# A change to a kernel

A Trainium2 kernel in raw Bass. Each change is traced through the code before it is run; then its result is given, and at the end why.

## The inputs

From the reference program:

~~~python
kernel_name = 'mk_decoder_postln_d1_seqx_r4_e0d5b6'
~~~

The reference program's inputs, by name, type and shape:

~~~text
x: float32 [2, 1024, 256]
ctx_1024: float32 [2, 77, 256]
mask_BxSxS2_ik1: int32 [2, 1024, 77]
L0_attn_Wq: float32 [256, 256]
L0_attn_Wk: float32 [256, 256]
L0_attn_Wv: float32 [256, 256]
L0_xattn_Wq: float32 [256, 256]
L0_xattn_bq: float32 [256]
L0_xattn_Wk: float32 [256, 256]
L0_xattn_bk: float32 [256]
L0_xattn_Wv: float32 [256, 256]
L0_xattn_bv: float32 [256]
L0_xattn_Wo: float32 [256, 256]
L0_xattn_bo: float32 [256]
L0_ffn_Wg: float32 [256, 8]
L0_ffn_bg: float32 [8]
L0_ffn_W1: float32 [8, 256, 512]
L0_ffn_b1: float32 [8, 512]
L0_ffn_W2: float32 [8, 512, 256]
L0_ffn_b2: float32 [8, 256]
L0_ffn_gamma: float32 [256]
L0_ffn_beta: float32 [256]
~~~

## The kernel

This version passes the check below. Parts that the changes do not touch are left out, as marked.

~~~python
from contextlib import ExitStack
import concourse.bass as bass
from concourse import mybir
ALU = mybir.AluOpType
ACT = mybir.ActivationFunctionType
AX_X = mybir.AxisListType.X
F32 = mybir.dt.float32
BF16 = mybir.dt.bfloat16
I32 = mybir.dt.int32
U32 = mybir.dt.uint32
P = 128
B, S, D = 2, 1024, 256
H, HD = 16, 16
SC = 77
NE, F = 8, 512
NT = B * S // P
C2 = D // P
TG = B * S // 512
# ... lines 19 to 30 left out
SR = 4
FAR = 3
HALF = H // 2
VC = -(-HALF * SC // P)
VROWS = [min(P, HALF * SC - c * P) for c in range(VC)]
# ... lines 36 to 44 left out
MAXROW = 96
KROWS = 98
# ... lines 47 to 56 left out
HT = NT // 2
# ... lines 58 to 60 left out
XB, YB = 8, 6
# ... lines 62 to 65 left out
def build(nc, t):
    with ExitStack() as ctx:
        def sb(name, shape, dt=F32):
            return ctx.enter_context(nc.sbuf_tensor(name, shape, dt))
        def sem(name):
            return ctx.enter_context(nc.semaphore(name))
        bank = [ctx.enter_context(nc.psum_tensor(f"bank{i}", [P, 512], F32)) for i in range(4, 8)]
        quad = ctx.enter_context(nc.psum_tensor("quad", [P, 4, 512], F32))
        bank = [quad[:, i, :] for i in range(4)] + [b[:, :] for b in bank]
# ... lines 75 to 80 left out
        ident = sb("ident", [P, P])
# ... lines 82 to 85 left out
        before = sb("before", [P, P])
# ... lines 87 to 91 left out
        x2T = wqkv[:, 0:2, :, :].rearrange("p a c d -> p (a c d)").rearrange("p (c q) -> p c q", c=C2)
        xres = sb("xres", [P, NT, D])
# ... lines 94 to 102 left out
        ctxT = context.enter_context(nc.sbuf_tensor("ctxT", [P, C2, B * SC], F32))
# ... lines 104 to 112 left out
        ranked = sb("ranked", [P, HT + 1, NE])
# ... lines 114 to 126 left out
        vbd = sb("vbd", [P, B, 2, VC, P])
# ... lines 128 to 173 left out
        sc2 = sb2("sc2", [P, SR, H, SC])
        max2 = sb2("max2", [P, SR, H])
        sum2 = sb2("sum2", [P, SR, H])
        inv2 = sb2("inv2", [P, SR, H])
        pT = sb2("pT", [P, 2, VC, 512])
# ... lines 179 to 190 left out
        yg = sb("yg", [P, HT, 2, D])
        loaded = {n: sem(n) for n in ("const_loaded", "soon_loaded", "late_loaded")}
        w_loaded = [sem(f"w_loaded{i}") for i in range(3)]
        xT_loaded = [sem(f"xT_loaded{i}") for i in range(TG)]
# ... lines 195 to 202 left out
        scores_ready, probs_ready, probs_used = map(sem, ("scores_ready", "probs_ready", "probs_used"))
        o_copied, o_turned, o_recip, o_normed = map(sem, ("o_copied", "o_turned", "o_recip", "o_normed"))
        out_stored = sem("out_stored")
# ... lines 206 to 211 stand in the diff
        s2_ready, s2_taken, s2_max, s2_shifted, p2_exp = map(sem, ("s2_ready", "s2_taken", "s2_max", "s2_shifted", "p2_exp"))
        s2_summed, s2_recip, p2_done, p2_turned, pT_done = map(sem, ("s2_summed", "s2_recip", "p2_done", "p2_turned", "pT_done"))
        o2_ready, o2T_done = sem("o2_ready"), sem("o2T_done")
        y2_ready, y2_done = sem("y2_ready"), sem("y2_done")
        x2_done, x2_turned, x2T_done, xrow_done, xlow_done = map(sem, ("x2_done", "x2_turned", "x2T_done", "xrow_done", "xlow_done"))
# ... lines 217 to 226 left out
        chosen_done, ranks_ready, ranks_taken, row_done, tab_done = map(sem, ("chosen_done", "ranks_ready", "ranks_taken", "row_done", "tab_done"))
# ... lines 228 to 232 left out
        yg_loaded = [sem(f"yg_loaded{i}") for i in range(HT // 2)]
        dest_done = sem("dest_done")
        mixed, normed = sem("mixed"), sem("normed")
# ... lines 236 to 247 stand in the diff
        SPREAD1 = [5 + j // 2 if j < HT else 1 + j for j in range(2 * HT)]
        JOBS = [(g, w, half) for b in range(B) for half in range(2) for g in (2 * b, 2 * b + 1) for w in (0, 1)]
        QK_JOBS, V_JOBS, EARLY_JOBS = 4 * TG, 2 * TG, 8
        QK_BANK = [(4, 5, 0, 1)[n % 4] if n < EARLY_JOBS else 7 for n in range(QK_JOBS)]
# ... lines 252 to 254 left out
        V_BANK = [6 + m % 2 for m in range(V_JOBS)]
# ... lines 256 to 264 left out
        def _(sp):
# ... lines 266 to 269 left out
            for g in range(2):
                load_input(g)
                if g == 0:
                    for i, n in enumerate(("wk", "wv")):
                        sp.dma_start(w_in[n][:, :, :], t[n + "T"].rearrange("(c p) n -> p c n", p=P)).then_inc(w_loaded[i + 1], 16)
                    sp.dma_start(ident[:, :], t["ident"]).then_inc(loaded["const_loaded"], 16)
# ... lines 276 to 388 left out
        def _(pe):
            def project(n, c):
# ... lines 391 to 397 left out
                mm = pe.matmul(bank[QK_BANK[n]], w_in[("wq", "wk")[w]][:, c, half * P:half * P + P], xT[:, c, g * 512:g * 512 + 512],
# ... lines 399 to 401 left out
            def project_v(m, steps):
# ... lines 403 to 413 left out
                for step in steps:
                    i, c = step // C2, step % C2
                    tok = g * 512 + (2 * pair + i) * P
                    mm = pe.matmul(bank[V_BANK[m]][:, i * D:(i + 1) * D], xT[:, c, tok:tok + P], w_in["wv"][:, c, :],
# ... lines 418 to 420 left out
            def project_k2(half):
# ... lines 422 to 424 left out
                for c in range(C2):
                    mm = pe.matmul(bank[6][:, half * B * SC:(half + 1) * B * SC], w_in["cwk"][:, c, half * P:half * P + P], ctxT[:, c, :],
# ... lines 427 to 429 left out
            def project_v2(b):
                for c in range(C2):
                    mm = pe.matmul(bank[7][0:SC, b * D:(b + 1) * D], ctxT[:, c, b * SC:(b + 1) * SC], w_in["cwv"][:, c, :],
# ... lines 433 to 435 left out
            def max_pair(u, k, p, halves=(0, 1)):
# ... lines 437 to 440 left out
                for e in halves:
                    mm = pe.matmul(bank[2 * (p % 2) + e], q, kstack[slot][0:MAXROW, j, e * 512:e * 512 + 512],
# ... lines 443 to 454 left out
            def scores(u, k, i):
                slot, half, kt, j = unit_slot(k), k % 2, i // 4, i % 4
                pe.wait_ge(probs_ready, u * STEPS + i + 1)
                mm = pe.matmul(bank[4 + i % 2], kstack[slot][0:KROWS, j, kt * P:kt * P + P],
# ... lines 459 to 494 left out
            def turn_x1(g):
# ... lines 496 to 501 left out
                elif g > 1:
                    pe.wait_ge(y2_done, g * 4 - 4)
                for c in range(C2):
                    for i in range(4):
                        tr = pe.transpose(bank[X1_BANK[g] + c][:, i * P:i * P + P], x1[:, i, c * P:c * P + P], ident[:, :])
                    tr.then_inc(x1_turned, 1)
            def project_q2(g, half):
                if half == 0:
                    pe.wait_ge(x1T_done, g * 2 + 2)
                for c in range(C2):
                    mm = pe.matmul(bank[Q2_BANK[g] + half], w_in["cwq"][:, c, half * P:half * P + P], x1T[:, c, :], start=(c == 0), stop=(c == C2 - 1))
                mm.then_inc(q2_ready, 1)
            def scores2(n, half):
                g, i = n // 4, n % 4
                if i == 0:
                    pe.wait_ge(q2_done, g * 2 + half + 1)
                if half == 0:
                    if n:
                        pe.wait_ge(s2_taken, n)
                    if n in SCORED:
# ... lines 522 to 528 stand in the diff
                                   kbd[:, g // 2, half, 4 * (e % 2):4 * (e % 2) + 4, :].rearrange("p h s -> p (h s)"),
                                   start=True, stop=True)
# ... lines 531 to 537 stand in the diff
                        pe.wait_ge(pT_done, m - 1)
                    for k, (half, c) in enumerate(chunks):
                        flat = sc2[:, n % SR, half * HALF:(half + 1) * HALF, :].rearrange("p h s -> p (h s)")
                        tr = pe.transpose(bank[4 + m % 2][0:VROWS[c], k * P:k * P + P], flat[:, c * P:c * P + VROWS[c]], ident[:, :])
# ... lines 542 to 562 stand in the diff
                    for c in range(C2):
                        mm = pe.matmul(bank[6 + i // 2][:, (i % 2) * D:(i % 2 + 1) * D], o2T[:, c, i * P:i * P + P], w_in["cwo"][:, c, :],
                                       start=(c == 0), stop=(c == C2 - 1))
                    mm.then_inc(y2_ready, 1)
# ... lines 567 to 575 stand in the diff
                    pe.wait_ge(x2_done, NT)
                    pe.wait_ge(tab_done, 1)
                    pe.wait_ge(s2_taken, NT)
                else:
                    pe.wait_ge(x2T_done, 2 * TG - 1)
                for i in range(4):
                    tr = pe.transpose(bank[3][:, i * P:i * P + P], xres[:, NT - 4 + i, c * P:c * P + P], ident[:, :])
                tr.then_inc(x2_turned, 1)
            def logits2(g):
                pe.wait_ge(x2T_done, 2 * g + 2)
                if g == TG - 2:
                    pe.wait_ge(s2_taken, NT)
                elif g:
                    pe.wait_ge(logits_taken, g)
                for i in range(4):
                    for c in range(C2):
                        mm = pe.matmul(LOGITS[g][:, i * NE:(i + 1) * NE], x2T[:, c, i * P:(i + 1) * P], wg[:, c, :],
                                       start=(c == 0), stop=(c == C2 - 1))
                mm.then_inc(logits_ready, 1)
            def rank(g):
                h = g // 2
                pe.wait_ge(chosen_done, g + 1)
                if h:
                    pe.wait_ge(logits_taken, TG)
                if g == 0:
                    pe.wait_ge(constants_done, 2)
                for i in range(4):
                    n = 4 * (g % 2) + i
                    pe.matmul(RANKS[h][:, n, :], before16[:, :], chosen[:, 4 * g + i, :], start=(n == 0), stop=True, skip_group_check=True)
                    later = chosen[:, 4 * g + i:4 * g + i + 1, :].to_broadcast([P, HT - n, NE])
                    mm = pe.matmul(RANKS[h][:, n + 1:HT + 1, :], ones16[:, :], later, start=(n == 0), stop=True, skip_group_check=True)
                mm.then_inc(ranks_ready, 1)
# ... lines 608 to 613 left out
            def turn_out(u):
# ... lines 615 to 617 left out
                for qt in range(4):
                    tr = pe.transpose(bank[7][:, qt * P:qt * P + P], outT[:, qt * P:qt * P + P], ident[:, :])
                tr.then_inc(o_turned, 1)
            def unit(it, k, last):
# ... lines 622 to 641 left out
                for m in range(KT):
# ... lines 643 to 660 left out
                    if last and k == 3:
# ... lines 662 to 667 left out
                        elif m in START2:
                            for half in range(2):
                                scores2(START2.index(m), half)
# ... lines 671 to 681 left out
            for n in range(NT):
                g, i = n // 4, n % 4
                def next_scores(half):
                    if n + FAR < NT:
                        scores2(n + FAR, half)
                if i == 1 and g < TG - 1:
# ... lines 688 to 705 stand in the diff
                    pe.wait_ge(xbT_done, m - 1)
                else:
                    pe.wait_ge(pT_done, 3 * NT - 1 + m)
                for c in range(4):
                    tr = pe.transpose(bank[4 + m % 2].bitcast(BF16)[:, c * P:(c + 1) * P], xb[:, m % XB, c * P:(c + 1) * P], ident16[:, :])
                tr.then_inc(xb_turned, 1)
            def hidden(m):
# ... lines 713 to 715 left out
                if m == 0:
                    pe.wait_ge(w_loaded_all, 32)
                    pe.wait_ge(s2_taken, NT)
# ... lines 719 to 723 left out
                for fc in range(FC):
                    terms = [(half, part, c) for c in range(C2) for half, part in ((0, 0), (0, 1), (1, 0))]
                    for k, (half, part, c) in enumerate(terms):
                        mm = pe.matmul(bank[m % 3][:, fc * P:(fc + 1) * P], w1[:, bass.ds(e, 1), half, c, fc * P:(fc + 1) * P].rearrange("p o f -> p (o f)"),
                                       xbT[:, m % 3, 2 * part + c, :], start=(k == 0), stop=(k == len(terms) - 1))
                mm.then_inc(h_ready, 1)
                return e
            def output(m, e):
# ... lines 732 to 734 left out
                else:
                    pe.wait_ge(y2_done, NT)
                terms = [(a, half, fc) for fc in range(FC) for a, half in ((hh, 0), (hl, 0), (hh, 1))]
                for k, (a, half, fc) in enumerate(terms):
# ... lines 739 to 745 stand in the diff
            project_o2(TG - 1)
            turn_block(2)
            experts.append(hidden(1))
            for m in range(BLOCKS):
# ... lines 750 to 756 left out
                elif m == 2:
                    logits2(TG - 1)
                elif m == 4:
                    rank(2)
                    rank(3)
        @block.vector
        def _(dve):
            def split_rest(n):
# ... lines 765 to 767 left out
                dve.tensor_tensor(rest[:, n % 2, :], bank[QK_BANK[n]], parts[:, n % RING, 0, :], ALU.subtract).then_inc(rest_done, 1)
# ... lines 769 to 771 left out
            def split_low(n):
                dve.wait_ge(mid_done, n + 1)
                dve.tensor_tensor(parts[:, n % RING, 2, :], rest[:, n % 2, :], parts[:, n % RING, 1, :], ALU.subtract).then_inc(parts_done, 1)
# ... lines 775 to 816 left out
            def link(ins):
                dve.wait_ge(chain, mark(ins))
            roots = [0]
            MEAN, VAR, RSTD, T0, T1, ROOT = range(6)
            def start_moments(lo, hi):
                row = [lnv[:, i, lo:hi] for i in range(8)]
                me, ve, mo, vo = (stats[:, lo:hi, i] for i in (1, 2, 4, 5))
                dve.tensor_tensor(row[T1], ve, vo, ALU.add).then_inc(chain, 1)
                dve.tensor_tensor(row[MEAN], me, mo, ALU.add).then_inc(chain, 1)
                links[0] += 2
                link(dve.tensor_tensor(row[T0], me, mo, ALU.subtract))
                dve.tensor_scalar(row[MEAN], row[MEAN], 0.5, None, ALU.mult).then_inc(chain, 1)
                dve.tensor_tensor(row[T0], row[T0], row[T0], ALU.mult).then_inc(chain, 1)
                links[0] += 2
                link(dve.tensor_scalar(row[T1], row[T1], 1.0 / D, EPS, ALU.mult, ALU.add))
                dve.scalar_tensor_tensor(row[VAR], row[T0], 0.25, row[T1], ALU.mult, ALU.add).then_inc(root_wanted, 1)
            def root_moments(lo, hi):
                row = [lnv[:, i, lo:hi] for i in range(8)]
                roots[0] += 1
                dve.wait_ge(root_done, roots[0])
                link(dve.tensor_tensor(row[T0], row[ROOT], row[ROOT], ALU.mult))
                link(dve.scalar_tensor_tensor(row[T0], row[T0], -0.5, row[VAR], ALU.mult, ALU.mult))
                link(dve.scalar_tensor_tensor(row[RSTD], row[T0], 1.5, row[ROOT], ALU.add, ALU.mult))
# ... lines 840 to 842 left out
            def add_attention(tiles):
                marks = {}
                for n in list(tiles) + [None]:
# ... lines 846 to 849 left out
                    for m in [m for m in marks if n is None or m < n]:
                        dve.wait_ge(chain, marks.pop(m))
                        bn = dve.bn_stats(stats[:, m, :], xres[:, m, :])
                return bn
            attn_v = attn[:, :, :, :, :].rearrange("p (b g) (f h) q c -> p b h q g f c", b=B, h=2)
            def norm_tile(out, n, src=xres):
                return dve.tensor_scalar(out, src[:, bass.ds(n, 1), :].rearrange("p o d -> p (o d)"),
                                         lnv[:, MEAN, bass.ds(n, 1)], lnv[:, RSTD, bass.ds(n, 1)], ALU.subtract, ALU.mult)
            def norm_x1(g):
                if g:
                    dve.wait_ge(x1_turned, g * 2)
                    dve.wait_ge(x1b_done, 4 * g)
                for i in range(4):
                    n = g * 4 + i
                    dve.tensor_scalar(x1[:, i, :], xres[:, n, :], lnv[:, MEAN, n:n + 1], lnv[:, RSTD, n:n + 1],
                                      ALU.subtract, ALU.mult).then_inc(x1_done, 1)
            def take(n):
                dve.wait_ge(s2_ready, n + 1)
                if n >= SR:
                    dve.wait_ge(p2_turned, 3 * (n - SR) + 3)
                dve.tensor_tensor(sc2[:, n % SR, :, :].rearrange("p (e h) s -> p e h s", e=4),
                                  quad[:, :, 0:4 * SC].rearrange("p e (h s) -> p e h s", s=SC),
                                  cap[:, n:n + 1, :].rearrange("p o (u s) -> p o u s", u=1).to_broadcast([P, 4, 4, SC]),
                                  ALU.min).then_inc(s2_taken, 1)
                dve.wait_ge(s2_taken, n + 1)
                dve.tensor_reduce(max2[:, n % SR, :], sc2[:, n % SR, :, :], AX_X, ALU.max).then_inc(s2_max, 1)
            def sum_probs(n):
                dve.wait_ge(p2_exp, n + 1)
# ... lines 878 to 883 stand in the diff
                    n = 4 * g + i
                    if i < 4:
                        dve.wait_ge(y2_ready, (n | 1) + 1)
                        dve.tensor_tensor(xres[:, n, :], bank[6 + i // 2][:, (i % 2) * D:(i % 2 + 1) * D], xres[:, n, :], ALU.add).then_inc(y2_done, 1)
                    if i:
                        dve.wait_ge(y2_done, n)
                        bn = dve.bn_stats(stats[:, n - 1, :], xres[:, n - 1, :])
                return bn
            def norm_x2(g):
                for n in range(4 * g, 4 * g + 4):
                    dve.tensor_scalar(xres[:, n, :], xres[:, n, :], lnv[:, MEAN, n:n + 1], lnv[:, RSTD, n:n + 1],
                                      ALU.subtract, ALU.mult).then_inc(x2_done, 1)
            def top_two(g):
                tiles = slice(4 * g, 4 * g + 4)
                dve.wait_ge(logits_ready, g + 1)
                dve.tensor_tensor(logits[:, tiles, :], LOGITS[g].rearrange("p (n e) -> p n e", e=NE),
                                  bg[:, :].rearrange("p (o e) -> p o e", o=1).to_broadcast([P, 4, NE]), ALU.add).then_inc(logits_taken, 1)
                dve.wait_ge(logits_taken, g + 1)
                for n in range(4 * g, 4 * g + 4):
                    mx = dve.max(top[:, n, :], logits[:, n, :])
                link(mx)
                for n in range(4 * g, 4 * g + 4):
                    mx = dve.max_index(topi[:, n, :], top[:, n, :], logits[:, n, :])
                link(mx)
                link(dve.tensor_copy(topf[:, tiles, :], topi[:, tiles, :]))
                for j in range(2):
                    pk = dve.tensor_tensor(pick[:, j, tiles, :], iota[:, 0:NE].rearrange("p (o e) -> p o e", o=1).to_broadcast([P, 4, NE]),
                                           topf[:, tiles, j:j + 1].to_broadcast([P, 4, NE]), ALU.is_equal)
                link(pk)
                dve.tensor_tensor(chosen[:, tiles, :], pick[:, 0, tiles, :], pick[:, 1, tiles, :], ALU.add).then_inc(chosen_done, 1)
                dve.tensor_copy(tag[:, tiles, 0], slots[:, tiles])
                dve.tensor_copy(tag[:, tiles, 1], topf[:, tiles, 0])
            def place(h):
                tiles = slice(HT * h, HT * h + HT)
                count, ends, starts = (blocks[:, i, :] for i in range(3))
                total = ranked[:, HT, :]
                dve.wait_ge(ranks_ready, 2 * h + 2)
                dve.tensor_copy(ranked[:, :, :], RANKS[h]).then_inc(ranks_taken, 1)
                dve.wait_ge(ranks_taken, h + 1)
                link(dve.tensor_tensor(fill[:, :, :], total.rearrange("p (e o) -> p e o", o=1).to_broadcast([P, NE, 8]),
                                       efull[:, :].rearrange("p (o j) -> p o j", o=1).to_broadcast([P, NE, 8]), ALU.is_gt))
                link(dve.tensor_reduce(count, fill[:, :, :], AX_X, ALU.add))
                link(dve.tensor_tensor(fill[:, :, :], upto[:, :, :], count.rearrange("p (o e) -> p o e", o=1).to_broadcast([P, NE, NE]), ALU.mult))
                link(dve.tensor_reduce(ends, fill[:, :, :], AX_X, ALU.add))
                link(dve.tensor_tensor(starts, ends, count, ALU.subtract))
                link(dve.scalar_tensor_tensor(spot[:, :, :], starts.rearrange("p (o e) -> p o e", o=1).to_broadcast([P, HT, NE]), float(P),
                                              ranked[:, 0:HT, :], ALU.mult, ALU.add))
                for j in range(2):
                    ml = dve.tensor_tensor(spots[:, j, :, :], pick[:, j, tiles, :], spot[:, :, :], ALU.mult)
                link(ml)
                link(dve.tensor_reduce(rowf[:, :, tiles], spots[:, :, :, :], AX_X, ALU.add))
                dve.tensor_copy(rowof[:, :, tiles], rowf[:, :, tiles]).then_inc(row_done, 1)
                link(dve.tensor_tensor(past[:, :, :], ends[:, 0:NE - 1].rearrange("p (o e) -> p o e", o=1).to_broadcast([P, HB, NE - 1]),
                                       iota[:, 0:HB].rearrange("p (i o) -> p i o", o=1).to_broadcast([P, HB, NE - 1]), ALU.is_le))
                link(dve.tensor_reduce(table[:, h, :], past[:, :, :], AX_X, ALU.add))
                dve.tensor_copy(tab[:, h, :], table[:, h, :]).then_inc(tab_done, 1)
                dve.tensor_tensor(gw[:, tiles, 0], top[:, tiles, 1], top[:, tiles, 0], ALU.subtract).then_inc(gap_done, 1)
# ... lines 941 to 946 left out
            def low_x2(g):
                for n in range(4 * g, 4 * g + 4):
                    dve.wait_ge(xrow_done, n + 1)
                    dve.tensor_tensor(xrow[:, n, D:2 * D], xres[:, n, :], xrow[:, n, 0:D], ALU.subtract).then_inc(xlow_done, 1)
# ... lines 951 to 972 left out
            def mix(g):
                h = g // 2
                for n in range(4 * g, 4 * g + 4):
                    dve.wait_ge(yg_loaded[n % HT // 2], 16 * h + 16)
                    ins = dve.scalar_tensor_tensor(acc[:, n, :], yg[:, n % HT, 0, :], gw[:, n, 2:3], xres[:, n, :], ALU.mult, ALU.add)
                link(ins)
                for n in range(4 * g, 4 * g + 4):
                    ins = dve.scalar_tensor_tensor(acc[:, n, :], yg[:, n % HT, 1, :], gw[:, n, 3:4], acc[:, n, :], ALU.mult, ALU.add)
# ... lines 981 to 989 left out
            def unit(it, k, last):
# ... lines 991 to 1013 left out
                if last and k == 3:
# ... lines 1015 to 1017 left out
                    take(0)
                    take(1)
                    sum_probs(0)
                    take(2)
                    norm_x1(1)
                    sum_probs(1)
                if last and k == 2:
# ... lines 1025 to 1027 left out
                    link(add_attention(range(KT)))
                    moments(0, KT)
                    norm_x1(0)
# ... lines 1031 to 1034 left out
                unit(3, k, True)
            normalise(UNITS - 1)
            for n in range(NT):
                g, i = n // 4, n % 4
# ... lines 1039 to 1070 stand in the diff
            start_moments(NT - 4, NT)
            def group_stats(k, g):
                dve.wait_ge(mixed if k == 0 else normed, g + 1)
                for n in range(4 * g, 4 * g + 4):
                    dve.bn_stats(stats[:, n, :], acc[:, n, :]).then_inc(stat_done, 1)
                dve.wait_ge(stat_done, 4 * ORDER.index((k, g)) + 4)
                start_moments(4 * g, 4 * g + 4)
            def first_norm(g):
                root_moments(4 * g, 4 * g + 4)
                dve.wait_ge(xb_done, g + 1)
                tiles = range(4 * g, 4 * g + 4)
                for n in tiles:
                    ins = dve.scalar_tensor_tensor(acc[:, n, :], acc[:, n, :], lnv[:, MEAN, n:n + 1], rows["gamma"][:, :], ALU.subtract, ALU.mult)
                link(ins)
                for n in tiles:
                    ins = dve.scalar_tensor_tensor(acc[:, n, :], acc[:, n, :], lnv[:, RSTD, n:n + 1], xbeta[n // HT][:, n % HT, :], ALU.mult, ALU.add)
                ins.then_inc(normed, 1)
            def last_moments(g):
                lo, hi = 4 * g, 4 * g + 4
                root_moments(lo, hi)
                dve.scalar_tensor_tensor(lnv[:, 6, lo:hi], lnv[:, MEAN, lo:hi], -1.0, lnv[:, RSTD, lo:hi], ALU.mult, ALU.mult).then_inc(mom_done, 1)
            def last_norm(g):
                root_moments(4 * g, 4 * g + 4)
                for n in range(4 * g, 4 * g + 4):
                    dve.tensor_scalar(acc[:, n, :], acc[:, n, :], lnv[:, MEAN, n:n + 1], lnv[:, RSTD, n:n + 1],
                                      ALU.subtract, ALU.mult).then_inc(last_done, 1)
            for m in range(BLOCKS):
                send_rows(m)
                split_hidden(m)
                if m:
                    keep_y(m - 1)
                if m == 0:
# ... lines 1103 to 1108 stand in the diff
                    top_two(TG - 1)
                elif m == 5:
                    place(1)
                elif m == 7:
# ... lines 1113 to 1134 left out
        def _(act):
            def high(n):
# ... lines 1137 to 1139 left out
                act.activation(parts[:, n % RING, 0, :], bank[QK_BANK[n]], ACT.Copy).then_inc(hi_done, 1)
# ... lines 1141 to 1174 left out
            for half in range(2):
                cp = act.activation(k2T[:, half, :], bank[6][:, half * B * SC:(half + 1) * B * SC], ACT.Identity, bias=cbk[:, half:half + 1])
# ... lines 1177 to 1179 left out
            def exps(u, k, i):
                n = u * STEPS + i
                act.wait_ge(scores_ready, n + 1)
# ... lines 1183 to 1189 stand in the diff
                if i == 0 and g:
                    act.wait_ge(o2_ready, 2 * g)
                for j, chunks in enumerate(TURNS):
                    if j == 2 and i == 1 and g < TG - 1:
# ... lines 1194 to 1197 left out
                    rows_ = VROWS[c]
                    dst = pT[0:rows_, half, c:c + k, i * P:i * P + P] if j < 2 else pT[0:rows_, :, c, i * P:i * P + P]
                    act.activation(dst, bank[4 + m % 2][0:rows_, 0:k * P].rearrange("p (k q) -> p k q", q=P), ACT.Copy).then_inc(pT_done, 1)
            def keep_x1T(g):
                for c in range(C2):
# ... lines 1203 to 1205 left out
                    act.activation(x1T[:, c, :], bank[X1_BANK[g] + c], ACT.Copy).then_inc(x1T_done, 1)
            def keep_q2(g):
                for half in range(2):
# ... lines 1209 to 1211 left out
                    act.activation(q2T[:, half, :], bank[Q2_BANK[g] + half], ACT.Identity, bias=cbq[:, half:half + 1]).then_inc(q2_done, 1)
            def keep_o2(g):
                for half in range(2):
# ... lines 1215 to 1217 left out
                    act.activation(o2T[:, half, :], bank[6 + half], ACT.Copy).then_inc(o2T_done, 1)
            def keep_x2(g):
                if g:
# ... lines 1221 to 1228 stand in the diff
            def keep_last(c):
                if c == 0:
                    act.wait_ge(logits_ready, TG - 1)
                act.wait_ge(x2_turned, 2 * (TG - 1) + c + 1)
                act.activation(x2T[:, c, :], bank[3], ACT.Copy).then_inc(x2T_done, 1)
                if c == 1:
                    keep_high(TG - 1)
            def unit(it, k, last):
                u = it * 4 + k
                for i in range(2, STEPS):
# ... lines 1239 to 1241 left out
                    if last and k == 3:
                        if i == 5:
                            keep_x1T(0)
                        elif i == 9:
                            keep_q2(0)
                        elif i == 4 * START2[1] + 5:
                            exp2(0)
                        elif i == 4 * START2[2] + 5:
                            exp2(1)
# ... lines 1251 to 1255 left out
                act.activation(outT[:, :], bank[6], ACT.Copy).then_inc(o_copied, 1)
# ... lines 1257 to 1263 left out
            for n in range(NT):
                g, i = n // 4, n % 4
                keep_turned(n)
                if i == 0 and g < TG - 1:
# ... lines 1268 to 1279 stand in the diff
                    act.wait_ge(h_ready, m - 2)
                act.activation(xbT[:, m % 3, :, :], bank[4 + m % 2].bitcast(BF16)[:, 0:4 * P].rearrange("p (c q) -> p c q", q=P), ACT.Copy).then_inc(xbT_done, 1)
            def relu(m):
# ... lines 1283 to 1290 left out
            def exp_gap(h):
                act.wait_ge(gap_done, h + 1)
                act.activation(gw[:, HT * h:HT * h + HT, 1], gw[:, HT * h:HT * h + HT, 0], ACT.Exp).then_inc(gap_exp, 1)
            def finish_tiles(g):
                act.wait_ge(mom_done, g + 1)
# ... lines 1296 to 1304 stand in the diff
                if m + 3 < BLOCKS:
                    keep_block(m + 3)
                if m in (1, 2):
                    keep_last(m - 1)
                elif m == 6:
# ... lines 1310 to 1315 left out
            for i in range(1, HT // 2, 2):
# ... lines 1317 to 1319 left out
        def _(pool):
# ... lines 1321 to 1336 left out
            pool.tensor_copy(ident16[:, :], ident[:, :]).then_inc(ones_set, 1)
# ... lines 1338 to 1342 left out
            for n in range(4):
                pool.wait_ge(mid_done, n + 1)
                pool.tensor_tensor(parts[:, n % RING, 2, :], rest[:, n % 2, :], parts[:, n % RING, 1, :], ALU.subtract).then_inc(low_done, 1)
# ... lines 1346 to 1375 left out
            def split_weights(e, k):
# ... lines 1377 to 1383 left out
                pool.tensor_tensor(two[:, 1, :], raw[:, :], two[:, 0, :], ALU.subtract).then_inc(w_split, 1)
# ... lines 1385 to 1399 left out
            def root(k, lo, hi):
                pool.wait_ge(root_wanted, k)
                pool.tensor_tensor(lnv[:, 5, lo:hi], lnv[:, 1, lo:hi], power[:, lo:hi], ALU.pow).then_inc(root_done, 1)
            def add_bias2(n):
                pool.wait_ge(x1_done, n // 4 * 4 + 4)
                pool.tensor_tensor(xres[:, n, :], x1[:, n % 4, :], rows["cbo"][:, :], ALU.add).then_inc(x1b_done, 1)
            def scatter(n, j):
                h = n // HT
                pool.wait_ge(row_done, h + 1)
                pool.wait_ge(xlow_done, n + 1)
                pool.indirect_dma_start(xs[h], bass.IndirectOffsetOnAxis(ap=rowof[:, j, n:n + 1], axis=0), xsend[:, n, :], None).then_inc(scattered[h], 16)
            def over_heads(v):
                return v.rearrange("p (h o) -> p h o", o=1).to_broadcast([P, H, SC])
            def shift(n):
                pool.wait_ge(s2_max, n + 1)
                sc = sc2[:, n % SR, :, :]
                pool.tensor_tensor(sc, sc, over_heads(max2[:, n % SR, :]), ALU.subtract).then_inc(s2_shifted, 1)
            def divide(n):
                pool.wait_ge(s2_recip, n + 1)
                sc = sc2[:, n % SR, :, :]
                pool.tensor_tensor(sc, sc, over_heads(inv2[:, n % SR, :]), ALU.mult).then_inc(p2_done, 1)
            root(1, 0, KT)
            for n in range(4):
                add_bias2(n)
            shift(0)
            shift(1)
# ... lines 1426 to 1457 stand in the diff
                pool.indirect_dma_start(ys[h], bass.IndirectOffsetOnAxis(ap=dest[:, m % XB:m % XB + 1], axis=0), ysb[:, m % YB, :], None, bounds_check=2 * S - 1, oob_is_err=False).then_inc(ys_stored[m % YB], 16)
            def add_beta(g):
                pool.wait_ge(x2_done, 4 * g + 4)
                pool.wait_ge(s2_ready, NT)
                pool.wait_ge(o2_ready, 2 * TG)
                own = slice(4 * (g % 2), 4 * (g % 2) + 4)
                pool.tensor_tensor(xbeta[g // 2][:, own, :], xres[:, 4 * g:4 * g + 4, :],
                                   rows["beta"][:, :].rearrange("p (o d) -> p o d", o=1).to_broadcast([P, 4, D]), ALU.add).then_inc(xb_done, 1)
            root(6, NT - 4, NT)
            for m in range(BLOCKS):
                send_block(m)
                for j, at in enumerate(SPREAD1):
                    if at == m:
                        pool.wait_ge(h_ready, m + 4)
                        scatter(HT + j // 2, j % 2)
                if m in (HB - 3, HB - 1, HB + 1, HB + 3):
                    add_beta((m - (HB - 3)) // 2)
                for g in range(2):
                    for k, at in enumerate((MIX, FIRST)):
                        if m == at[g] + 1:
                            root(7 + ORDER.index((k, g)), 4 * g, 4 * g + 4)
# ... lines 1479 to 1509 left out
~~~

## The check

Each version is built for the chip and then run in the instruction-level simulator with its race detector on. The run must end, and the outputs must be finite and agree with the reference within bounds. A version can fail by a data race, a semaphore race, a deadlock, NaN or inf, wrong values, a read of memory that it has not written, or a refusal by the build. The simulator fills memory that was never written with NaN and refuses most reads of bytes that still belong to an earlier tile.

## Change 1, to the kernel above

~~~diff
--- before.py
+++ after.py
@@ -206,6 +206,7 @@
         mask_step = sem("mask_step")
         cross_ready, k2_done, v2_done = sem("cross_ready"), sem("k2_done"), sem("v2_done")
         chain, root_wanted, root_done = map(sem, ("chain", "root_wanted", "root_done"))
+        last_shifted, last_divided = sem("last_shifted"), sem("last_divided")
         x1_done, x1_turned, x1T_done, x1b_done = map(sem, ("x1_done", "x1_turned", "x1T_done", "x1b_done"))
         v2_placed, v2_zeroed = sem("v2_placed"), sem("v2_zeroed")
         q2_ready, q2_done = sem("q2_ready"), sem("q2_done")
@@ -236,12 +237,12 @@
         block = ctx.enter_context(nc.Block())
         ORDER = [(0, 0), (1, 0), (0, 1), (1, 1), (0, 2), (0, 3), (1, 2), (1, 3)]
         X1_BANK, Q2_BANK = [0, 6, 6, 6], [2, 6, 6, 6]
-        DIVIDED = ((1,), (1, 2), (), (1,))
         START2 = (2, 3, 5)
         LOGITS = [bank[i][:, c:c + 4 * NE] for i, c in ((0, FREE), (0, FREE), (2, 0), (3, 0))]
         RANKS = [bank[3][:, c:c + (HT + 1) * NE].rearrange("p (n e) -> p n e", e=NE) for c in (FREE, 128)]
         Y_BANK = (6, 7)
         SCORED = (9, 13)
+        X2_BANK = (6, 6, 0)
         BLOCKS = 2 * HB
         MIX, FIRST, LAST = (HB + 6, HB + 12), (HB + 9, HB + 15), (HB + 12, HB + 18)
         FETCHED = HB + 9
@@ -522,7 +523,7 @@
                         logits2(SCORED.index(n))
                     elif n - 1 in SCORED:
                         pe.wait_ge(logits_taken, SCORED.index(n - 1) + 1)
-                if n == NT - 1 and half == 1:
+                if n == NT - 2 and half == 1:
                     pe.wait_ge(ranks_taken, 1)
                 for e in (2 * half, 2 * half + 1):
                     mm = pe.matmul(bank[e][:, 0:4 * SC], q2T[:, half, i * P:i * P + P],
@@ -531,7 +532,10 @@
                 if half == 1:
                     mm.then_inc(s2_ready, 1)
             def turn_probs(n, between):
-                pe.wait_ge(p2_done, n + 1)
+                if n < NT - 2:
+                    pe.wait_ge(p2_done, n + 1)
+                else:
+                    pe.wait_ge(last_divided, n - NT + 3)
                 for j, chunks in enumerate(TURNS):
                     m = 3 * n + j
                     if m >= 2:
@@ -542,21 +546,18 @@
                     tr.then_inc(p2_turned, 1)
                     if j:
                         between(j - 1)
-            def values2(g, ranked):
-                pe.wait_ge(pT_done, 12 * g + 12)
-                pe.wait_ge(q2_done, min(2 * g + 4, 2 * TG))
-                if g:
-                    pe.wait_ge(y2_done, 4 * g)
-                    pe.wait_ge(x2T_done, 2 * g)
-                for half in range(2):
-                    for c in range(VC):
-                        mm = pe.matmul(bank[6 + half], vbd[0:VROWS[c], g // 2, half, c, :], pT[0:VROWS[c], half, c, :],
-                                       start=(c == 0), stop=(c == VC - 1))
+            def values2(g, half, queries=slice(0, 4 * P)):
+                if half == 0:
+                    pe.wait_ge(pT_done, 12 * g + 3 * (queries.stop // P))
+                    pe.wait_ge(q2_done, min(2 * g + 4, 2 * TG))
+                    if g:
+                        pe.wait_ge(y2_done, 4 * g)
+                        pe.wait_ge(x2T_done, min(2 * g, 2 * TG - 4))
+                for c in range(VC):
+                    mm = pe.matmul(bank[6 + half][:, queries], vbd[0:VROWS[c], g // 2, half, c, :], pT[0:VROWS[c], half, c, queries],
+                                   start=(c == 0), stop=(c == VC - 1))
+                if queries.stop == 4 * P:
                     mm.then_inc(o2_ready, 1)
-                    if ranked and half == 0:
-                        pe.wait_ge(s2_taken, NT - 1)
-                        rank(0)
-                        rank(1)
             def project_o2(g):
                 pe.wait_ge(o2T_done, g * 2 + 2)
                 for i in range(4):
@@ -567,9 +568,11 @@
             def turn_x2(g):
                 pe.wait_ge(x2_done, g * 4 + 4)
                 pe.wait_ge(q2_done, min(2 * g + 6, 2 * TG))
+                if g == TG - 2:
+                    pe.wait_ge(s2_taken, NT)
                 for c in range(C2):
                     for i in range(4):
-                        tr = pe.transpose(bank[6 + c][:, i * P:i * P + P], xres[:, 4 * g + i, c * P:c * P + P], ident[:, :])
+                        tr = pe.transpose(bank[X2_BANK[g] + c][:, i * P:i * P + P], xres[:, 4 * g + i, c * P:c * P + P], ident[:, :])
                     tr.then_inc(x2_turned, 1)
             def turn_last(c):
                 if c == 0:
@@ -688,18 +691,29 @@
                     turn_probs(n, lambda k: [project_q2(g + 1, half) for half in range(2)] if k == 0 else None)
                     for half in range(2):
                         next_scores(half)
+                elif i == 3 and g < TG - 1:
+                    turn_probs(n, lambda k: None)
                 else:
                     turn_probs(n, next_scores)
                 if i == 0 and g < TG - 1:
                     turn_x1(g + 1)
-                if i == 1 and g:
+                if i == 1 and 0 < g < TG - 1:
                     turn_x2(g - 1)
-                if n == NT - 1:
-                    logits2(TG - 2)
-                    break
-                if i == 3:
-                    values2(g, n == NT - 5)
+                if i == 3 and g < TG - 1:
+                    values2(g, 0)
+                    if n == NT - 5:
+                        pe.wait_ge(s2_taken, NT - 2)
+                        rank(0)
+                        rank(1)
+                    next_scores(0)
+                    values2(g, 1)
+                    next_scores(1)
                     project_o2(g)
+                elif n in (NT - 3, NT - 1):
+                    for half in range(2):
+                        values2(g, half, slice((i - 1) * P, (i + 1) * P))
+            turn_x2(TG - 2)
+            logits2(TG - 2)
             def turn_block(m):
                 pe.wait_ge(xb_loaded[m % XB], 16 * (m // XB) + 16)
                 if m >= 2:
@@ -739,7 +753,6 @@
                     mm = pe.matmul(bank[Y_BANK[m % 2]][:, 0:D], a[:, m % 2, fc, :],
                                    w2[:, bass.ds(e, 1), half, fc, :].rearrange("p o d -> p (o d)"), start=(k == 0), stop=(k == len(terms) - 1))
                 mm.then_inc(y_ready, 1)
-            values2(TG - 1, False)
             turn_block(0)
             turn_block(1)
             experts = [hidden(0)]
@@ -878,6 +891,17 @@
                 dve.tensor_reduce(sum2[:, n % SR, :], sc2[:, n % SR, :, :], AX_X, ALU.add).then_inc(s2_summed, 1)
                 dve.wait_ge(s2_summed, n + 1)
                 dve.reciprocal(inv2[:, n % SR, :], sum2[:, n % SR, :]).then_inc(s2_recip, 1)
+            def over_heads(v):
+                return v.rearrange("p (h o) -> p h o", o=1).to_broadcast([P, H, SC])
+            def last_shift():
+                n = NT - 1
+                dve.wait_ge(s2_max, n + 1)
+                sc = sc2[:, n % SR, :, :]
+                dve.tensor_tensor(sc, sc, over_heads(max2[:, n % SR, :]), ALU.subtract).then_inc(last_shifted, 1)
+            def last_divide(n):
+                dve.wait_ge(s2_recip, n + 1)
+                sc = sc2[:, n % SR, :, :]
+                dve.tensor_tensor(sc, sc, over_heads(inv2[:, n % SR, :]), ALU.mult).then_inc(last_divided, 1)
             def residual2(g):
                 dve.wait_ge(x1b_done, 4 * g + 4)
                 for i in range(5):
@@ -1039,32 +1063,43 @@
                 if n == 0:
                     dve.wait_ge(o_normed, UNITS + 1)
                     add_attention((KT + 4, KT + 5))
-                elif n == 2:
+                if i == 1:
+                    sum_probs(n + 1)
+                    if 0 < g < TG - 1:
+                        root_moments(4 * g - 4, 4 * g)
+                        norm_x2(g - 1)
+                    if g == TG - 1:
+                        last_divide(n + 1)
+                    sum_probs(n + 2)
+                    if g == TG - 1:
+                        last_divide(n + 2)
+                elif i in (0, 3) and 1 < n + 1 < NT:
+                    sum_probs(n + 1)
+                if i == 0 and g:
+                    bn = residual2(g - 1)
+                    link(bn)
+                    start_moments(4 * g - 4, 4 * g)
+                if i == 3 and g == 1:
+                    norm_x1(3)
+                if n == NT - 5:
+                    place(0)
+                if n + FAR < NT:
+                    take(n + FAR)
+                if n + FAR == NT - 1:
+                    last_shift()
+                if n + FAR in SCORED:
+                    top_two(SCORED.index(n + FAR))
+                if n == 2:
                     bn = add_attention((KT + 6, KT + 7))
                     link(bn)
                     start_moments(KT, NT)
                 elif n == 3:
                     root_moments(KT, NT)
                     norm_x1(2)
-                for m in DIVIDED[i]:
-                    if 1 < n + m < NT:
-                        sum_probs(n + m)
-                if i == 0 and g:
-                    bn = residual2(g - 1)
-                    link(bn)
-                    start_moments(4 * g - 4, 4 * g)
-                    root_moments(4 * g - 4, 4 * g)
-                    norm_x2(g - 1)
-                if n + FAR < NT:
-                    take(n + FAR)
-                if n + FAR in SCORED:
-                    top_two(SCORED.index(n + FAR))
-                if i == 2 and g == 1:
-                    norm_x1(3)
-                if i == 2 and g:
+                if i == 2 and 0 < g < TG - 1:
                     low_x2(g - 1)
-                if n == NT - 5:
-                    place(0)
+            root_moments(NT - 8, NT - 4)
+            norm_x2(TG - 2)
             top_two(TG - 2)
             bn = residual2(TG - 1)
             link(bn)
@@ -1103,6 +1138,8 @@
                     root_moments(NT - 4, NT)
                     norm_x2(TG - 1)
                     weigh(0)
+                elif m == 1:
+                    low_x2(TG - 2)
                 elif m == 2:
                     low_x2(TG - 1)
                 elif m == 3:
@@ -1183,7 +1220,10 @@
                 act.wait_ge(probs_used, n + 1)
                 act.activation(probs[:, i % PR, :], bank[4 + i % 2], ACT.Exp, scale=INV4).then_inc(probs_ready, 1)
             def exp2(n):
-                act.wait_ge(s2_shifted, n + 1)
+                if n < NT - 1:
+                    act.wait_ge(s2_shifted, n + 1)
+                else:
+                    act.wait_ge(last_shifted, 1)
                 act.activation(sc2[:, n % SR, :, :], sc2[:, n % SR, :, :], ACT.Exp, scale=INV4).then_inc(p2_exp, 1)
             def keep_turned(n):
                 g, i = n // 4, n % 4
@@ -1221,8 +1261,7 @@
                     act.wait_ge(logits_ready, g)
                 for c in range(C2):
                     act.wait_ge(x2_turned, 2 * g + c + 1)
-                    act.activation(x2T[:, c, :], bank[6 + c], ACT.Copy).then_inc(x2T_done, 1)
-                keep_high(g)
+                    act.activation(x2T[:, c, :], bank[X2_BANK[g] + c], ACT.Copy).then_inc(x2T_done, 1)
             def keep_high(g):
                 for n in range(4 * g, 4 * g + 4):
                     act.activation(xrow[:, n, 0:D], xres[:, n, :], ACT.Copy).then_inc(xrow_done, 1)
@@ -1268,12 +1307,13 @@
                     keep_x1T(g + 1)
                 if n == NT - 1:
                     break
+                if n + FAR - 1 < NT:
+                    exp2(n + FAR - 1)
                 if i == 3:
                     keep_o2(g)
-                if n + FAR - 1 < NT:
-                    exp2(n + FAR - 1)
-                if i == 1 and g:
+                if i == 1 and 0 < g < TG - 1:
                     keep_x2(g - 1)
+                    keep_high(g - 1)
             def keep_block(m):
                 act.wait_ge(xb_turned, m + 1)
                 if m >= 3:
@@ -1296,9 +1336,11 @@
                 for n in range(4 * g, 4 * g + 4):
                     act.activation(acc[:, n, :], acc[:, n, :], ACT.Identity, bias=lnv[:, 6, n:n + 1], scale=lnv[:, 2, n:n + 1]).then_inc(out_done, 1)
             keep_o2(TG - 1)
+            keep_x2(TG - 2)
             keep_block(0)
             keep_block(1)
             exp_gap(0)
+            keep_high(TG - 2)
             keep_block(2)
             for m in range(BLOCKS):
                 relu(m)
@@ -1426,32 +1468,32 @@
             divide(0)
             shift(2)
             divide(1)
-            for n in range(NT):
+            for n in range(NT - 3):
                 g, i = n // 4, n % 4
-                for m in DIVIDED[i]:
-                    if 1 < n + m < NT:
-                        divide(n + m)
+                if i == 1:
+                    divide(n + 1)
+                    divide(n + 2)
+                elif i in (0, 3) and n:
+                    divide(n + 1)
+                if n == NT - 5:
+                    for k in range(2):
+                        for j in range(2):
+                            scatter(k, j)
+                elif n == NT - 4:
+                    for j in range(2):
+                        scatter(2, j)
+                if i == 0 and g:
+                    root(2 + g, 4 * g - 4, 4 * g)
+                if n + FAR < NT - 1:
+                    shift(n + FAR)
+                if i in (1, 2) and g < TG - 1:
+                    add_bias2(4 * g + 2 + 2 * i)
+                    add_bias2(4 * g + 3 + 2 * i)
                 if n == 2:
                     root(2, KT, NT)
-                if i == 0 and g:
-                    root(2 + g, 4 * g - 4, 4 * g)
-                if n == NT - 4:
-                    for i in range(2, 4):
-                        for j in range(2):
-                            scatter(i, j)
-                if n + FAR < NT:
-                    shift(n + FAR)
-                if i < 2 and 4 * (g + 1) < NT:
-                    add_bias2(4 * g + 4 + 2 * i)
-                    add_bias2(4 * g + 5 + 2 * i)
-                if n == NT - 5:
-                    for i in range(0, 2):
-                        for j in range(2):
-                            scatter(i, j)
-                elif n == NT - 3:
-                    for i in range(4, HT):
-                        for j in range(2):
-                            scatter(i, j)
+            for k in range(3, HT):
+                for j in range(2):
+                    scatter(k, j)
             def send_block(m):
                 h = m // HB
                 pool.wait_ge(y_done, m + 1)
~~~

### Trace

**Step 1. Inventory.**
- Semaphores `last_shifted` and `last_divided` are added. `DIVIDED` goes, and `X2_BANK = (6, 6, 0)` appears.
- PE: the `ranks_taken` wait moves to scores2(14). `turn_probs` waits on `last_divided` for tiles 14 and 15. `values2` is split by half and by query range. `turn_x2` takes its bank from `X2_BANK`. The loop tail is rewritten.
- DVE: `last_shift` and `last_divide` are new. The loop body is reordered, and `low_x2(2)` moves to m == 1.
- ACT: `exp2(15)` waits on `last_shifted`. `keep_high` leaves `keep_x2`. `exp2` now precedes `keep_o2`. `keep_x2(2)` and `keep_high(2)` move behind the loop.
- Pool: the loop stops after n = 12, with divide, scatter, shift, bias and root reordered.

Constants: NT 16, TG 4, SR 4, FAR 3, VC 5, HT 8.

**Step 2. Are all 16 tiles shifted, summed and divided exactly once?**
Pool shifts 0 to 2 before the loop, then `n + FAR < NT - 1` gives 3 to 14. Tile 15 is `last_shift` at DVE n = 12, directly after take(15).
Pool divides 0 and 1, then 2, 3 (n=1), 4 (n=3), 5 (n=4), 6, 7, 8, 9, 10, 11, 12 (n=11), 13 (n=12). `p2_done` ends at 14.
DVE sums 2, 3 at n=1, 4 at n=3, and so on to 13 at n=12. At n=13 come sum 14, divide 14, sum 15, divide 15. At n=15, `1 < 16 < 16` is false.
turn_probs(13) waits `p2_done` 14. Tiles 14 and 15 wait `n - NT + 3` = 1 and 2. ACT exp2(15), at n=13, waits `last_shifted` 1. Every count is reachable, and no printed line waits for `p2_done` or `s2_shifted` at 16.

**Step 3. Are the new DVE operands ordered and legal?**
`last_shift` waits `s2_max` 16, which follows the reduce that itself waited `s2_taken` 16. `last_divide(n)` waits `s2_recip` n+1. The Trainium skill's VectorE page says that the pipeline drain does not make a same-engine read-after-write safe; these waits supply the semaphore.
The main operand is SBUF in place, and the second is an SBUF broadcast starting on the same partition, so the hang rule over differing quadrants does not apply. `over_heads` is defined locally before use.
inv2 slot 3 was last read by Pool divide(11). take(15) waits `p2_turned` 36, which follows that divide, so sum_probs(15) overwrites it safely.

**Step 4. Does the split `values2(3, ...)` lose or mix data?**
At n=13, queries 0:256 wait `pT_done` 36 + 6 = 42, which is tiles 12 and 13 turned. At n=15, queries 256:512 wait 48.
keep_turned(14) writes pT columns 256:384 while the first part reads 0:256, so they are disjoint.
The second part's start flag clears the bits of bank 6 but not the data, as the PSUM page of the Trainium skill says, and the first part's group is already complete. Columns 0:256 survive.
`o2_ready` rises only where stop is 512: to 7 and 8. keep_o2(3) therefore sees both parts.
Does anything use banks 6 and 7 between n=13 and n=15? turn_x1 and project_q2 stop at g=2, and turn_x2(2) moved to banks 0 and 1. Nothing does. Before the first part, `y2_done` 12 frees the y2 data, and `x2T_done` min(6, 4) = 4 covers the transposes of groups 0 and 1, the only ones in those banks.

**Step 5. turn_x2(2) in banks 0 and 1.**
It waits `s2_taken` 16, so every score read is over. LOGITS[0] and LOGITS[1] in bank 0 were taken before scores2(14), which waits `logits_taken` 2.
keep_x2(2) reads `bank[X2_BANK[g] + c]`, the same banks. Could hidden(0) or hidden(1) overwrite them early? logits2(2) stands before both on PE and waits `x2T_done` 6, so both copies have finished.

**Step 6. Ranks at n=11.**
scores2 up to 13 have been issued, and `wait_ge(s2_taken, NT - 2)` means take(13) has finished, so no DVE read of bank 3 overlaps rank(0) and rank(1). `chosen_done` 2 comes from top_two(1) at DVE n=10.
scores2(14, 1) then writes bank 3 after `ranks_taken` 1. DVE n=11 runs sum_probs(12), place(0), then take(14), so the rank read precedes the take that needs scores2(14). In the opposite order the two would have locked; here they do not.

**Step 7. Deadlock over the reordered queues.**
n=3: scores2(6, 0) needs `s2_taken` 6 (DVE n=2). keep_o2(0) follows exp2(5), whose shift is Pool n=2. project_o2(0) then feeds residual2(0) at DVE n=4.
n=5: DVE sum_probs(7) needs exp2(7), at ACT n=5 after keep_turned(5). That needs divide(5) (Pool n=4) and shift(7) (Pool n=4, after root(3), which needs DVE n=4). It closes. keep_x2(0) comes after exp2(7), and norm_x2(0) comes before sum_probs(7).
n=11 and 12: divide(12) precedes the scatters. The scatters need `row_done` 1 (place(0)) and `xlow_done` up to 3, set at DVE n=6. residual2(2) needs project_o2(2), which follows scores2(14, 1).
Tail: DVE norm_x2(2), PE turn_x2(2), ACT keep_o2(3) then keep_x2(2), PE logits2(2), DVE top_two(2). keep_o2(3) needs only values2(3), which no longer waits for `x2T_done` 6. There is no cycle.

**Step 8. Bias, moments, rows.**
add_bias2: `4g + 2 + 2i` with i = 1, 2 gives 4g+4 to 4g+7. norm_x1(2) at DVE n=3 waits `x1b_done` 8 (Pool n=2). norm_x1(3) at n=7 waits 12 (Pool n=6) and `x1_turned` 6 (PE n=4).
Roots: start and root alternate in pairs. Pool's 2, 3, 4, 5 match DVE at n=2, 4, 8, 12, and the fifth `root_moments` stands behind the loop, before the next `start_moments`.
xrow: keep_high runs 0, 1, 2, 3 in order, and low_x2 runs at n=6, n=10, m=1, m=2. `xrow_done` and `xlow_done` stay in tile order. Scatters of half 0 total 4 + 2 + 10 = 16.

**Step 9. Unseen lines.**
The SP loads into reused buffers are left out, and a wait there on `p2_done` or `s2_shifted` at 16 would hang. Nothing printed shows one.

**Step 10. Weighing.**
No fault was found. The riskiest new access is the write of banks 0 and 1 by turn_x2(2) next to hidden(0) and hidden(1). It is closed by `s2_taken` NT in front and by logits2(2)'s wait on `x2T_done` 6 behind. The forecast is that the version passes, with the remaining doubt on the unprinted waits.

Verdict before the run: it passes the check (chance of passing: 80 in 100).

### Result

The version passed the check. It also gave the right result on a Trainium2 chip.

## Why change 1 passed

A near version failed with a data race:

~~~text
PsumBankConflict: PSUM bank conflict (core 0): DVE READ(quad) and the earlier PE WRITE(quad) both use PSUM bank 7, partitions 0-31, and nothing orders them: the earlier instruction is PE instruction #2010 and engine DVE is only synchronized with PE instructions through #2001.
Prior Instruction I-4071 :  PE Matmult out=[dt.float32@quad_set+1536:[[2048, 128], [1, 308]]] in=[dt.float32@kbd_set+2156:[[2464, 128], [1, 308]], dt.float32@q2T_set+768:[[1024, 128], [1, 128]]] start_tensor_calc=True stop_tensor_calc=True tile_size=(128, 128) tile_position=(0, 0)  update:S[s2_ready]++1
[cut]
~~~

From that version to this one:

~~~diff
--- before.py
+++ after.py
@@ -524,5 +524,5 @@
                     elif n - 1 in SCORED:
                         pe.wait_ge(logits_taken, SCORED.index(n - 1) + 1)
-                if n == NT - 1 and half == 1:
+                if n == NT - 2 and half == 1:
                     pe.wait_ge(ranks_taken, 1)
                 for e in (2 * half, 2 * half + 1):
~~~

The change issues `rank(0)` and `rank(1)` before `scores2(14)`; the old order issued them after it. `RANKS[0]` lies in `bank[3]`, which is also the e = 3 target of `scores2(14, 1)`. DVE's `place(0)` copies the ranks out of that bank. The line that keeps PE behind this copy is `if n == NT - 2 and half == 1:` with `pe.wait_ge(ranks_taken, 1)`.

The near version still had `NT - 1`, so only tile 15 waited. Its message shows a PE write at quad+1536, which is 3 x 512, of 308 = 4 x 77 columns with `s2_ready`: the e = 3 matmul. Nine matmuls lie from the last rank matmul to it: two of `scores2(14, 0)`, five of `values2(g, 1)`, two of `scores2(14, 1)`. That equals #2010 - #2001, if waits carry no number. The DVE read is not named; it is likely `place(0)`'s copy.

In the old kernel scores2(14) came before the ranks, so the wait at tile 15 sufficed. The rule, from the message and the Trainium skill's PSUM page, is per bank and quadrant, whatever the columns. DVE runs `place(0)` before `take(14)`, so the wait cannot deadlock.

The trace in hindsight. Step 6 decided the case: it runs `ranks_taken` 1 before the bank 3 write of `scores2(14, 1)` and shows that `place(0)` precedes `take(14)` on DVE. Step 10 ranks the banks 0 and 1 write as riskiest, while the near version broke at the place that step 6 closed. The pass settles step 9's doubt for this build: no left-out wait hung. Step 7's claim that keep_o2(3) needs only values2(3) rested on left-out lines.

To carry over. When work that shares a PSUM bank is moved ahead of another writer on the same engine, recheck which iteration is now the first to write that bank after it, and whether the guard's index moved with it. Then check that the reader that releases the guard is queued before any instruction that waits on the guarded write.
